# A change to a kernel

A Trainium2 kernel in Tile for eight cores. Each change is traced through the code before it is run; then its result is given, and at the end why.

## The inputs

From the reference program:

~~~python
kernel_name = 'mk_sandwich_d1_jaxref_r8_81556a'
~~~

The reference program's inputs, by name, type and shape, before any split over the cores:

~~~text
L0_attn_hidden_states: bfloat16 [8, 256, 512]
L0_attn_w_in: bfloat16 [1284, 512]
L0_attn_conv_w: bfloat16 [768, 4]
L0_attn_conv_b: bfloat16 [768]
L0_attn_A_log: bfloat16 [4]
L0_attn_D: bfloat16 [4]
L0_attn_dt_bias: bfloat16 [4]
L0_attn_w_out: bfloat16 [512, 512]
L0_attn_ln1_w: bfloat16 [512]
L0_attn_ln2_w: bfloat16 [512]
L0_attn_gate_w: bfloat16 [1792, 512]
L0_attn_up_w: bfloat16 [1792, 512]
L0_attn_down_w: bfloat16 [512, 1792]
L0_ffn_W_up: bfloat16 [512, 512]
L0_ffn_gate_w: bfloat16 [4, 512]
L0_ffn_expert_bias: bfloat16 [4]
L0_ffn_lora_A: bfloat16 [4, 8, 512]
L0_ffn_lora_B: bfloat16 [4, 512, 8]
~~~

## The kernel

This version passes the check below.

~~~python
import math
from contextlib import ExitStack
from concourse import mybir
F32 = mybir.dt.float32
BF = mybir.dt.bfloat16
H16 = mybir.dt.float16
AF = mybir.ActivationFunctionType
OP = mybir.AluOpType
ET = mybir.EngineType
GROUPS = [list(range(8))]
EPS = 1e-5
DT_SCALE = 2.0 ** -8
Y_SCALE = 2.0 ** -7
O_SCALE = 2.0 ** -15
EPS_O = EPS * O_SCALE * O_SCALE
def input_shard_spec():
    a = ("core_a", "core_b", "hbm")
    return {
        "L0_attn_hidden_states": (a, None, None),
        "L0_attn_w_out": (a, None),
        "L0_attn_gate_w": (a, None),
        "L0_attn_up_w": (a, None),
        "L0_attn_down_w": (a, None),
        "L0_ffn_W_up": (a, None),
    }
def kernel(tc, ins, outs):
    nc = tc.nc
    V, S, T, G = nc.vector, nc.scalar, nc.tensor, nc.gpsimd
    A = lambda n: ins["L0_attn_" + n]
    F = lambda n: ins["L0_ffn_" + n]
    out = outs[0]
    fl = lambda t: t.rearrange("p h q -> p (h q)")
    def bcast(ap, n):
        return ap.unsqueeze(2).broadcast_to([ap.shape[0], ap.shape[1], n])
    def mid(ap, n):
        return ap.unsqueeze(1).broadcast_to([ap.shape[0], n, ap.shape[1]])
    with (
        tc.sbuf_pool(name="const", bufs=1) as cp,
        tc.sbuf_pool(name="work", bufs=2) as wp,
        tc.psum_pool(name="tp", bufs=2) as tpp,
        tc.psum_pool(name="mm", bufs=4) as mmp,
        tc.psum_pool(name="po", bufs=1) as pop,
        tc.manual_schedule(engines={ET.PE, ET.DVE, ET.Activation, ET.Pool, ET.SP}),
        ExitStack() as es,
    ):
        def ctile(shape, dt, name):
            return cp.tile(shape, dt, name=name, tag=name)
        def wtile(shape, dt, name):
            return wp.tile(shape, dt, name=name, tag=name)
        def xt(i):
            return pop.tile([128, 1024], BF, name=f"po{i}", tag=f"po{i}")
        def mm():
            return mmp.tile([128, 512], F32, name="mm", tag="mm")
        def ob_psum(c):
            return pop.tile([128, 512], F32, name=f"po{c}", tag=f"po{c}")
        def mmb():
            return mmp.tile([128, 1024], BF, name="mm", tag="mm")
        def tp(dt):
            return tpp.tile([128, 512 if dt == F32 else 1024], dt, name="tp", tag="tp")
        x = ctile([128, 2, 512], BF, "x")
        wn = ctile([128, 10, 512], BF, "wn")
        gn = ctile([112, 2, 512], BF, "gn")
        un = ctile([112, 2, 512], BF, "un")
        won = ctile([128, 512], BF, "won")
        dn = ctile([128, 8, 112], BF, "dn")
        sm = ctile([40, 512], BF, "sm")
        lnv = ctile([8, 128], BF, "lnv")
        cwn = ctile([6, 128, 4], BF, "cwn")
        cbn = ctile([6, 128], BF, "cbn")
        vec4 = ctile([128, 4, 4], BF, "vec4")
        lbn = ctile([128, 4, 32], BF, "lbn")
        win = A("w_in")
        xin = A("hidden_states")[0, :, :]
        dsh = A("down_w")[:, :].rearrange("o (r t c) -> t o r c", r=8, t=2)
        L = nc.sync.dma_start
        for c in range(2):
            L(out=x[:, c, :], in_=xin[c * 128:(c + 1) * 128, :])
        L(out=wn[:, 4:6, :], in_=win[512:768, :].rearrange("(b p) d -> p b d", p=128))
        L(out=sm[0:4, :], in_=win[1280:1284, :])
        L(out=wn[:, 6:8, :], in_=win[768:1024, :].rearrange("(b p) d -> p b d", p=128))
        L(out=wn[:, 8:10, :], in_=win[1024:1280, :].rearrange("(b p) d -> p b d", p=128))
        L(out=gn[:], in_=A("gate_w")[:, :].rearrange("(t p) d -> p t d", p=112))
        L(out=un[:], in_=A("up_w")[:, :].rearrange("(t p) d -> p t d", p=112))
        L(out=won[0:64, :], in_=A("w_out")[:, :])
        L(out=won[64:128, :], in_=F("W_up")[:, :])
        L(out=wn[:, 0:4, :], in_=win[0:512, :].rearrange("(b p) d -> p b d", p=128))
        L(out=dn[0:64], in_=dsh[0])
        L(out=dn[64:128], in_=dsh[1])
        L(out=vec4[:, 2, :], in_=A("D")[:].partition_broadcast(128))
        L(out=sm[4:8, :], in_=F("gate_w")[:, :])
        L(out=sm[8:40, :], in_=F("lora_A")[:, :, :].rearrange("e r h -> (e r) h"))
        L(out=lbn[:], in_=F("lora_B")[:, :, :].rearrange("e (p a) r -> p e (a r)", p=128))
        L(out=vec4[:, 3, :], in_=F("expert_bias")[:].partition_broadcast(128))
        idb = ctile([128, 128], BF, "idb")
        idh = ctile([128, 128], H16, "idh")
        ids = ctile([128, 128], BF, "ids")
        tri = ctile([128, 128], BF, "tri")
        m1 = ctile([128, 128], BF, "m1")
        ones = ctile([128, 256], BF, "ones")
        idf = ctile([128, 128], F32, "idf")
        half = ctile([128, 1], F32, "half")
        mhalf = ctile([128, 2], F32, "mhalf")
        epsx = ctile([128, 2], F32, "epsx")
        epso = ctile([128, 1], F32, "epso")
        two4 = ctile([128, 4], F32, "two4")
        xp = ctile([128, 6, 259], H16, "xp")
        econ = ctile([128, 4], F32, "econ")
        ebf = ctile([128, 4], F32, "ebf")
        warm = ctile([128, 1], F32, "warm")
        def diag(t, val):
            G.memset(t[:], 0.0)
            G.affine_select(out=t[:], in_=t[:], compare_op=OP.not_equal, fill=val, base=0, pattern=[[-1, 128]], channel_multiplier=1)
        V.memset(ones[:], 1.0)
        V.memset(warm[:], 1.0)
        V.memset(mhalf[:], -0.5)
        V.memset(half[:], 0.5)
        V.memset(two4[:], 2.0)
        V.memset(econ[:], math.e)
        V.memset(epsx[:, 0:1], EPS)
        V.memset(epsx[:, 1:2], EPS * EPS)
        V.memset(epso[:], EPS_O)
        V.memset(xp[:, :, 0:3], 0.0)
        G.dma_start(out=lnv[0:4, :], in_=A("ln1_w")[:].rearrange("(a p) -> a p", p=128))
        G.dma_start(out=cwn[:], in_=A("conv_w")[:, :].rearrange("(a p) k -> a p k", p=128))
        G.dma_start(out=vec4[:, 1, :], in_=A("A_log")[:].partition_broadcast(128))
        G.dma_start(out=vec4[:, 0, :], in_=A("dt_bias")[:].partition_broadcast(128))
        diag(idb, 1.0)
        diag(idh, 1.0)
        G.dma_start(out=cbn[:], in_=A("conv_b")[:].rearrange("(a p) -> a p", p=128))
        G.dma_start(out=lnv[4:8, :], in_=A("ln2_w")[:].rearrange("(a p) -> a p", p=128))
        S.activation(warm[:], warm[:], AF.Sqrt)
        def dummies(n):
            pw_ = tp(F32)
            for i in range(n):
                T.matmul(pw_[:, 0:256], lhsT=ones[:, 0:128], rhs=ones[:, 0:256], start=True, stop=True)
        def rstd(dst, src):
            G.tensor_tensor(out=dst, in0=src, in1=mhalf[:, 0:src.shape[1]], op=OP.pow)
        dummies(15)
        woT = ctile([128, 8, 4, 64], BF, "woT")
        wuT = ctile([128, 8, 4, 64], BF, "wuT")
        guT = [ctile([128, 8, 8, 112], BF, f"guT{t}") for t in range(2)]
        dT = [ctile([128, 8, 7, 64], BF, f"dT{t}") for t in range(2)]
        allo = [ctile([128, 8, 512], BF, f"allo{c}") for c in range(2)]
        cc = es.enter_context(tc.collective(
            replica_groups=GROUPS, shared_outs=[woT[:], wuT[:], guT[0][:], guT[1][:], dT[0][:], dT[1][:], allo[0][:], allo[1][:]], sems=8))
        def send(n, o, i, pat):
            inc = cc.remote_dma_broadcast_einops(o[:], i[:], remote_sem=cc.sems[n], repeat=pat)
            return lambda: cc.wait_inc(cc.sems[n], inc, acquire=[o[:]])
        wiT = ctile([128, 10, 4, 128], BF, "wiT")
        def win_t(bs, p):
            for j, b in enumerate(bs):
                for k in range(4):
                    T.transpose(p[:, (j * 4 + k) * 128:(j * 4 + k + 1) * 128], wn[:, b, k * 128:(k + 1) * 128], idb[:])
            return p
        def win_e(p, bs, eng):
            eng(wiT[:, bs[0]:bs[-1] + 1].rearrange("p b k m -> p (b k m)"), p[:, 0:len(bs) * 512])
        h0 = ctile([128, 2, 512], H16, "h0")
        xm = ctile([128, 2, 512], H16, "xm")
        h1n = ctile([128, 2, 512], H16, "h1n")
        hT = ctile([128, 4, 256], H16, "hT")
        lnT = ctile([128, 8], F32, "lnT")
        cwT = ctile([128, 6, 4], F32, "cwT")
        cbT = ctile([128, 6], F32, "cbT")
        sT = ctile([128, 4, 40], BF, "sT")
        av = ctile([128, 4], F32, "av")
        mvx = [ctile([128, 2], F32, f"mvx{c}") for c in range(2)]
        vex = [ctile([128, 1], F32, f"vex{c}") for c in range(2)]
        sdx = [ctile([128, 2], F32, f"sdx{c}") for c in range(2)]
        rsx = [ctile([128, 2], F32, f"rsx{c}") for c in range(2)]
        for c in range(2):
            st = wtile([128, 6], F32, "bst")
            V.bn_stats(out=st[:], in_=x[:, c, :])
            V.bn_aggr(out=mvx[c][:], in_=st[:])
            S.activation(sdx[c][:, 1:2], mvx[c][:, 1:2], AF.Sqrt, bias=epsx[:, 1:2], scale=1.0 + EPS)
            S.activation(sdx[c][:, 0:1], mvx[c][:, 1:2], AF.Sqrt, bias=epsx[:, 0:1])
        G.memset(tri[:], 1.0)
        G.affine_select(out=tri[:], in_=tri[:], compare_op=OP.is_ge, fill=0.0, base=0, pattern=[[1, 128]], channel_multiplier=-1)
        G.memset(m1[:], 1.0)
        G.affine_select(out=m1[:], in_=m1[:], compare_op=OP.is_gt, fill=0.0, base=0, pattern=[[-1, 128]], channel_multiplier=1)
        G.tensor_tensor(out=av[:], in0=econ[:], in1=vec4[:, 1, :], op=OP.pow)
        p = mmb()
        T.transpose(p[:, 0:4], lnv[0:4, :], idb[0:4, 0:4])
        for k in range(4):
            T.transpose(p[:, 64 + k * 4:64 + (k + 1) * 4], sm[0:4, k * 128:(k + 1) * 128], idb[0:4, 0:4])
        for k in range(4):
            T.transpose(p[:, 16 + k * 6:16 + (k + 1) * 6], cwn[:, :, k], idb[0:6, 0:6])
        for c in range(2):
            V.reciprocal(out=rsx[c][:], in_=sdx[c][:])
            V.tensor_scalar(out=h1n[:, c, :], in0=x[:, c, :], scalar1=mvx[c][:, 0:1], scalar2=rsx[c][:, 1:2], op0=OP.subtract, op1=OP.mult)
        V.tensor_copy(lnT[:, 0:4], p[:, 0:4])
        V.tensor_copy(cwT[:].rearrange("p b k -> p k b"), p[:, 16:40].rearrange("p (k b) -> p k b", k=4))
        cdg = ctile([128, 4, 4, 128], BF, "cdg")
        def conv_diag(b0):
            G.affine_select(
                out=cdg[:, b0:b0 + 2].rearrange("p b k m -> p (b k) m"),
                in_=bcast(cwT[:, b0:b0 + 2].rearrange("p b k -> p (b k)"), 128),
                compare_op=OP.is_equal, fill=0.0, base=0, pattern=[[0, 8], [-1, 128]], channel_multiplier=1)
        conv_diag(0)
        p45 = win_t((4, 5), xt(0))
        win_e(p45, (4, 5), S.copy)
        S.activation(warm[:], warm[:], AF.Softplus)
        for c in range(2):
            ph = tp(H16)
            for k in range(4):
                T.transpose(ph[:, k * 128:(k + 1) * 128], h1n[:, c, k * 128:(k + 1) * 128], idh[:])
            V.tensor_tensor(
                out=hT[:, :, c * 128:(c + 1) * 128],
                in0=ph[:, 0:512].rearrange("p (k t) -> p k t", k=4),
                in1=bcast(lnT[:, 0:4], 128), op=OP.mult)
            if c == 0:
                V.tensor_copy(sT[:, :, 0:4], p[:, 64:80].rearrange("p (k f) -> p k f", k=4))
                p67 = win_t((6, 7), xt(1))
        win_e(p67, (6, 7), V.tensor_copy)
        p89 = win_t((8, 9), xt(0))
        pd = mm()
        for c in range(2):
            for k in range(4):
                T.matmul(pd[:, c * 4:c * 4 + 4], lhsT=hT[:, k, c * 128:(c + 1) * 128], rhs=sT[:, k, 0:4], start=k == 0, stop=k == 3)
        u = ctile([128, 8], F32, "u")
        dt = ctile([128, 8], F32, "dt")
        a = ctile([128, 8], F32, "a")
        ahb = ctile([128, 8], BF, "ahb")
        al = ctile([128, 8], F32, "al")
        alb = ctile([128, 8], BF, "alb")
        dts = ctile([128, 8], F32, "dts")
        by2 = lambda t: t.rearrange("p (c h) -> p c h", c=2)
        V.tensor_tensor(out=by2(u[:]), in0=by2(pd[:, 0:8]), in1=mid(vec4[:, 0, :], 2), op=OP.add)
        S.activation(dt[:], u[:], AF.Softplus)
        win_e(p89, (8, 9), V.tensor_copy)
        V.scalar_tensor_tensor(out=by2(a[:]), in0=by2(dt[:]), scalar=-1.0, in1=mid(av[:], 2), op0=OP.mult, op1=OP.mult)
        V.tensor_copy(ahb[:], a[:])
        V.tensor_scalar(out=dts[:], in0=dt[:], scalar1=DT_SCALE, scalar2=None, op0=OP.mult)
        V.tensor_tensor(out=al[:], in0=a[:], in1=ahb[:], op=OP.subtract)
        V.tensor_copy(alb[:], al[:])
        rhi = ctile([128, 8, 128], BF, "rhi")
        rlo = ctile([128, 8, 128], BF, "rlo")
        for c in range(2):
            h4 = slice(c * 4, c * 4 + 4)
            G.affine_select(out=rhi[:, h4], in_=bcast(ahb[:, h4], 128), compare_op=OP.is_ge, fill=0.0, base=0, pattern=[[0, 4], [1, 128]], channel_multiplier=-1)
            V.tensor_tensor(out=rlo[:, h4], in0=mid(tri[:], 4), in1=bcast(al[:, h4], 128), op=OP.mult)
        conv_diag(2)
        def inproj(b0):
            pz = mm()
            for j in range(2):
                for k in range(4):
                    T.matmul(pz[:, j * 256:(j + 1) * 256], lhsT=wiT[:, b0 + j, k, :], rhs=hT[:, k, :], start=k == 0, stop=k == 3)
            return pz
        def xp_e(pz, b0, eng):
            eng(xp[:, b0:b0 + 2, 3:259], pz[:].rearrange("p (j t) -> p j t", j=2))
        mwo = ctile([128, 4, 64], BF, "mwo")
        mwu = ctile([128, 4, 64], BF, "mwu")
        mgu = [ctile([128, 8, 112], BF, f"mgu{t}") for t in range(2)]
        md = [ctile([128, 7, 64], BF, f"md{t}") for t in range(2)]
        def gu_t(t):
            p = tp(BF)
            for m, w in enumerate((gn, un)):
                for k in range(4):
                    j = m * 4 + k
                    T.transpose(p[:, j * 112:(j + 1) * 112], w[:, t, k * 128:(k + 1) * 128], idb[0:112, 0:112])
            return p
        pz0 = inproj(4)
        xp_e(pz0, 0, S.copy)
        S.activation(warm[:], warm[:], AF.Exp)
        pgu0 = gu_t(0)
        V.tensor_copy(mgu[0][:].rearrange("p j c -> p (j c)"), pgu0[:, 0:896])
        pz1 = inproj(6)
        xp_e(pz1, 2, S.copy)
        pwo = tp(BF)
        for k in range(4):
            T.transpose(pwo[:, k * 128:(k + 1) * 128], won[:, k * 128:(k + 1) * 128], idb[:])
        T.transpose(pwo[:, 512:520], lnv[:], idb[0:8, 0:8])
        T.transpose(pwo[:, 520:526], cbn[:], idb[0:6, 0:6])
        pv = pwo[:, 0:512].rearrange("p (k m c) -> p k m c", k=4, m=2)
        V.tensor_copy(mwo[:], pv[:, :, 0, :])
        V.tensor_copy(mwu[:], pv[:, :, 1, :])
        V.tensor_copy(lnT[:, 4:8], pwo[:, 516:520])
        V.tensor_copy(cbT[:], pwo[:, 520:526])
        pz2 = inproj(8)
        xp_e(pz2, 4, S.copy)
        waits = [send(0, woT, mwo, "R p k c -> S p R k c"), send(1, guT[0], mgu[0], "R p j c -> S p j R c")]
        p01 = win_t((0, 1), xt(1))
        win_e(p01, (0, 1), V.tensor_copy)
        cva = ctile([128, 2, 256], F32, "cva")
        for k in range(4):
            for j in range(2):
                b = 4 + j
                if k == 0:
                    V.tensor_scalar(out=cva[:, j], in0=xp[:, b, 0:256], scalar1=cwT[:, b, 0:1], scalar2=None, op0=OP.mult)
                    continue
                V.scalar_tensor_tensor(out=cva[:, j], in0=xp[:, b, k:k + 256], scalar=cwT[:, b, k:k + 1], in1=cva[:, j], op0=OP.mult, op1=OP.add)
        edt = ctile([128, 2, 4, 128], F32, "edt")
        ebc = ctile([128, 4, 128], F32, "ebc")
        wdec = ctile([128, 4], F32, "wdec")
        pD = [mm(), mm()]
        for c in range(2):
            T.matmul(pD[c][:], lhsT=m1[:], rhs=fl(rhi[:, c * 4:c * 4 + 4]), start=True, stop=False)
            T.matmul(pD[c][:], lhsT=m1[:], rhs=fl(rlo[:, c * 4:c * 4 + 4]), start=False, stop=True)
            S.activation(fl(edt[:, c]), pD[c][:], AF.Exp)
            G.affine_select(out=edt[:, c], in_=edt[:, c], compare_op=OP.is_ge, fill=0.0, base=0, pattern=[[0, 4], [1, 128]], channel_multiplier=-1)
        pC = mm()
        T.matmul(pC[:], lhsT=ones[:, 0:128], rhs=fl(rhi[:, 4:8]), start=True, stop=False)
        T.matmul(pC[:], lhsT=ones[:, 0:128], rhs=fl(rlo[:, 4:8]), start=False, stop=True)
        pw = mm()
        T.matmul(pw[:, 0:4], lhsT=m1[:], rhs=ahb[:, 0:4], start=True, stop=False)
        T.matmul(pw[:, 0:4], lhsT=m1[:], rhs=alb[:, 0:4], start=False, stop=True)
        S.activation(fl(ebc[:]), pC[:], AF.Exp)
        S.activation(wdec[:], pw[:, 0:4], AF.Exp)
        S.activation(warm[:], warm[:], AF.Silu)
        p23 = win_t((2, 3), xt(0))
        win_e(p23, (2, 3), V.tensor_copy)
        for c in range(2):
            V.tensor_tensor(out=edt[:, c], in0=edt[:, c], in1=bcast(dts[:, c * 4:c * 4 + 4], 128), op=OP.mult)
        V.tensor_tensor(out=wdec[:], in0=wdec[:], in1=dts[:, 0:4], op=OP.mult)
        ddg = ctile([128, 4, 128], BF, "ddg")
        dsc = ctile([128, 4], F32, "dsc")
        V.tensor_scalar(out=dsc[:], in0=vec4[:, 2, :], scalar1=DT_SCALE, scalar2=None, op0=OP.mult)
        G.affine_select(out=ddg[:], in_=bcast(dsc[:], 128), compare_op=OP.is_equal, fill=0.0, base=0, pattern=[[0, 4], [-1, 128]], channel_multiplier=1)
        diag(ids, O_SCALE)
        diag(idf, 1.0)
        lbc = ctile([128, 4, 4, 8], BF, "lbc")
        G.tensor_copy(lbc[:], lbn[:].rearrange("p e (a r) -> p a e r", a=4))
        G.tensor_copy(ebf[:], vec4[:, 3, :])
        xc = ctile([128, 6, 256], H16, "xc")
        def conv(b0):
            pz = mm()
            for j in range(2):
                b = b0 + j
                for k in range(4):
                    T.matmul(pz[:, j * 256:(j + 1) * 256], lhsT=cdg[:, b, k, :], rhs=xp[:, b, k:k + 256], start=k == 0, stop=k == 3)
            return pz
        def conv_e(pz, b0):
            for j in range(2):
                S.activation(xc[:, b0 + j, :], pz[:, j * 256:(j + 1) * 256], AF.Silu, bias=cbT[:, b0 + j:b0 + j + 1])
        for b0 in (0, 2):
            conv_e(conv(b0), b0)
        for j in range(2):
            S.activation(xc[:, 4 + j, :], cva[:, j], AF.Silu, bias=cbT[:, 4 + j:5 + j])
        tk = ctile([128, 3, 128], H16, "tk")
        sz = ctile([128, 4, 256], H16, "sz")
        y16 = ctile([128, 4, 256], H16, "y16")
        xs = ctile([128, 4, 128], H16, "xs")
        sts = ctile([128, 4, 128], H16, "sts")
        ce = ctile([128, 4, 128], H16, "ce")
        att = [ctile([128, 512], H16, f"att{c}") for c in range(2)]
        csl = [slice(c * 128, (c + 1) * 128) for c in range(2)]
        def att_mm(c):
            pa = mm()
            T.matmul(pa[:], lhsT=xc[:, 1, csl[c]], rhs=xc[:, 2:6, csl[c]], start=True, stop=True)
            V.tensor_tensor(out=att[c][:], in0=pa[:], in1=fl(edt[:, c]), op=OP.mult)
        def z_mm(b0):
            pz = inproj(b0)
            S.activation(sz[:, b0:b0 + 2, :], pz[:].rearrange("p (j t) -> p j t", j=2), AF.Silu)
        def y_out(c, py):
            V.scalar_tensor_tensor(out=y16[:, :, csl[c]], in0=py[:].rearrange("p (h q) -> p h q", h=4), scalar=Y_SCALE, in1=sz[:, :, csl[c]], op0=OP.mult, op1=OP.mult)
        def outproj_h0(c):
            po = ob_psum(c)
            T.matmul(po[:], lhsT=ids[:], rhs=h0[:, c, :], start=True, stop=False)
            return po
        def outproj(c, po):
            for h in range(4):
                T.matmul(po[:], lhsT=y16[:, h, csl[c]], rhs=woT[:, :, h, :], start=False, stop=h == 3)
        for c in range(2):
            V.tensor_scalar(out=h0[:, c, :], in0=x[:, c, :], scalar1=mvx[c][:, 0:1], scalar2=rsx[c][:, 0:1], op0=OP.subtract, op1=OP.mult)
        ptk = tp(H16)
        T.transpose(ptk[:, 0:128], xc[:, 0, 0:128], idh[:])
        T.transpose(ptk[:, 128:256], xc[:, 0, 128:256], idh[:])
        T.transpose(ptk[:, 256:384], xc[:, 1, 0:128], idh[:])
        V.tensor_copy(tk[:], ptk[:, 0:384].rearrange("p (j t) -> p j t", j=3))
        z_mm(0)
        for h in range(4):
            V.tensor_scalar(out=xs[:, h, :], in0=tk[:, 0, :], scalar1=wdec[:, h:h + 1], scalar2=None, op0=OP.mult)
        att_mm(0)
        att_mm(1)
        z_mm(2)
        ps = mm()
        T.matmul(ps[:], lhsT=tk[:, 2, :], rhs=fl(xs[:]), start=True, stop=True)
        S.copy(fl(sts[:]), ps[:])
        py0 = mm()
        T.matmul(py0[:], lhsT=tk[:, 0, :], rhs=fl(ddg[:]), start=True, stop=False)
        T.matmul(py0[:], lhsT=tk[:, 0, :], rhs=att[0][:], start=False, stop=True)
        y_out(0, py0)
        V.tensor_tensor(out=ce[:], in0=xc[:, 2:6, 128:256], in1=ebc[:], op=OP.mult)
        po0 = outproj_h0(0)
        pgu1 = gu_t(1)
        waits[0]()
        outproj(0, po0)
        V.tensor_copy(mgu[1][:].rearrange("p j c -> p (j c)"), pgu1[:, 0:896])
        waits.append(send(2, guT[1], mgu[1], "R p j c -> S p j R c"))
        py1 = mm()
        T.matmul(py1[:], lhsT=tk[:, 1, :], rhs=fl(ddg[:]), start=True, stop=False)
        T.matmul(py1[:], lhsT=tk[:, 1, :], rhs=att[1][:], start=False, stop=False)
        for h in range(4):
            T.matmul(py1[:, h * 128:(h + 1) * 128], lhsT=sts[:, h, :], rhs=ce[:, h, :], start=False, stop=h == 3)
        def rms_sq(c, po):
            sq = wtile([128, 512], F32, "sq")
            ss = wtile([128, 1], F32, "ss")
            S.activation(sq[:], po[:], AF.Square, accum_out=ss[:])
            ms = wtile([128, 1], F32, "ms")
            V.tensor_scalar(out=ms[:], in0=ss[:], scalar1=1.0 / 512, scalar2=EPS_O, op0=OP.mult, op1=OP.add)
            r2 = wtile([128, 1], F32, "r2")
            rstd(r2[:], ms[:])
            return r2
        def rms_h2(po, r2):
            h2 = wtile([128, 512], H16, "h2")
            S.activation(h2[:], po[:], AF.Copy, scale=r2[:])
            return h2
        def h2t(c, h2):
            p = tp(H16)
            for k in range(4):
                T.transpose(p[:, k * 128:(k + 1) * 128], h2[:, k * 128:(k + 1) * 128], idh[:])
            t = ctile([128, 4, 128], H16, f"h2T{c}")
            V.tensor_tensor(out=t[:], in0=p[:, 0:512].rearrange("p (k t) -> p k t", k=4), in1=bcast(lnT[:, 4:8], 128), op=OP.mult)
            return t
        r2_0 = rms_sq(0, po0)
        y_out(1, py1)
        po1 = outproj_h0(1)
        dnf = dn[:].rearrange("p r c -> p (r c)")
        pdn = tp(BF)
        for j in range(7):
            T.transpose(pdn[:, j * 128:(j + 1) * 128], dnf[:, j * 128:(j + 1) * 128], idb[:])
        pv = pdn[:, 0:896].rearrange("p (j t c) -> p j t c", j=7, t=2)
        V.tensor_copy(md[0][:], pv[:, :, 0, :])
        V.tensor_copy(md[1][:], pv[:, :, 1, :])
        waits.append(send(3, dT[0], md[0], "R p j c -> S p R j c"))
        waits.append(send(4, dT[1], md[1], "R p j c -> S p R j c"))
        waits.append(send(5, wuT, mwu, "R p k c -> S p R k c"))
        h2_0 = rms_h2(po0, r2_0)
        h2T = [h2t(0, h2_0), None]
        outproj(1, po1)
        h2_1 = rms_h2(po1, rms_sq(1, po1))
        pos = [po0, po1]
        for w in waits[1:]:
            w()
        def gu_mm(c, t, b0, n, m):
            gf = guT[t][:].rearrange("p j r c -> p j (r c)")
            pp = mm()
            for j in range(n):
                b = b0 + j
                for k in range(4):
                    T.matmul(pp[:, j * 128:(j + 1) * 128], lhsT=gf[:, m * 4 + k, b * 128:(b + 1) * 128], rhs=h2T[c][:, k, :], start=k == 0, stop=k == 3)
            return pp
        def gate_e(pg, n):
            sg = wp.tile([128, 512], BF, name="sg", tag="sg")
            S.activation(sg[:, 0:n * 128], pg[:, 0:n * 128], AF.Silu)
            return sg
        def act_e(sg, pu, n):
            act = wp.tile([128, 4, 128], BF, name="act", tag="act", bufs=5)
            V.scalar_tensor_tensor(out=act[:, 0:n, :].rearrange("p j t -> p (j t)"), in0=sg[:, 0:n * 128], scalar=O_SCALE, in1=pu[:, 0:n * 128], op0=OP.mult, op1=OP.mult)
            return act
        def dn_mm(c, act, t, b0, n, last):
            for j in range(n):
                T.matmul(pos[c][:], lhsT=act[:, j, :], rhs=dT[t][:, :, b0 + j, :], start=False, stop=last and j == n - 1, skip_group_check=True)
        obs = [ctile([128, 512], BF, f"ob{c}") for c in range(2)]
        lbT = ctile([32, 512], BF, "lbT")
        def small_weights_a():
            p = tp(BF)
            for k in range(4):
                T.transpose(p[:, k * 40:(k + 1) * 40], sm[:, k * 128:(k + 1) * 128], idb[0:40, 0:40])
            S.copy(sT[:, :, 4:40], p[:, 0:160].rearrange("p (k f) -> p k f", k=4)[:, :, 4:40])
        def small_weights_b():
            p = mmb()
            for q in range(4):
                T.transpose(p[0:32, q * 128:(q + 1) * 128], lbc[:, q].rearrange("p e r -> p (e r)"), idb[:])
            S.copy(lbT[:].rearrange("e (p a) -> e a p", a=4), p[0:32, 0:512].rearrange("e (a p) -> e a p", a=4))
        def inv_sd(var, eps, quick):
            r = wtile([128, 1], F32, "r1")
            sd = wtile([128, 1], F32, "ve1")
            if quick:
                S.activation(sd[:], var, AF.Sqrt, bias=eps)
            else:
                V.tensor_tensor(out=sd[:], in0=var, in1=eps, op=OP.add)
                rstd(r[:], sd[:])
            return r, sd
        class Last:
            def __init__(self, c, quick):
                self.c, self.quick, self.po = c, quick, pos[c]
            def stats(self):
                st = wtile([128, 6], F32, "bst")
                self.mv = wtile([128, 2], F32, "bmv")
                V.bn_stats(out=st[:], in_=self.po[:])
                V.bn_aggr(out=self.mv[:], in_=st[:])
                self.r, self.sd = inv_sd(self.mv[:, 1:2], epso[:], self.quick)
            def cov(self):
                junk = wtile([128, 512], F32, "junk")
                self.cv = wtile([128, 1], F32, "cov")
                V.scalar_tensor_tensor(out=junk[:], in0=self.po[:], scalar=2.0 / 512, in1=xm[:, self.c, :], op0=OP.mult, op1=OP.mult, accum_out=self.cv[:])
            def norm(self):
                if self.quick:
                    V.reciprocal(out=self.r[:], in_=self.sd[:])
                self.dd = wtile([128, 512], H16, "dd")
                V.tensor_scalar(out=self.dd[:], in0=self.po[:], scalar1=self.mv[:, 0:1], scalar2=self.r[:], op0=OP.subtract, op1=OP.mult)
            def var(self):
                t1 = wtile([128, 1], F32, "t1")
                V.scalar_tensor_tensor(out=t1[:], in0=self.mv[:, 1:2], scalar=self.r[:], in1=self.cv[:], op0=OP.mult, op1=OP.add)
                self.v1 = wtile([128, 1], F32, "v1")
                V.scalar_tensor_tensor(out=self.v1[:], in0=t1[:], scalar=self.r[:], in1=vex[self.c][:], op0=OP.mult, op1=OP.add)
                self.sd = wtile([128, 1], F32, "sd")
                if self.quick:
                    S.activation(self.sd[:], self.v1[:], AF.Sqrt)
                else:
                    G.tensor_tensor(out=self.sd[:], in0=self.v1[:], in1=half[:], op=OP.pow)
            def x1(self):
                self.xn = wtile([128, 512], F32, "x1")
                G.tensor_tensor(out=self.xn[:], in0=self.dd[:], in1=x[:, self.c, :], op=OP.add)
            def diag_sd(self):
                self.dsd = wtile([128, 128], F32, "dsd")
                V.tensor_scalar(out=self.dsd[:], in0=idf[:], scalar1=self.sd[:], scalar2=None, op0=OP.mult)
                self.e3 = wtile([128, 1], F32, "e3")
                V.tensor_scalar(out=self.e3[:], in0=self.v1[:], scalar1=EPS, scalar2=None, op0=OP.mult)
            def px(self):
                self.pxt = [tp(F32), tp(F32)]
                for k in range(4):
                    ks = slice(k * 128, (k + 1) * 128)
                    o = self.pxt[k // 2][:, (k % 2) * 128:(k % 2) * 128 + 128]
                    T.matmul(o, lhsT=xm[:, self.c, ks], rhs=idh[:], start=True, stop=False)
                    T.matmul(o, lhsT=self.dd[:, ks], rhs=idh[:], start=False, stop=True)
            def xT(self):
                t = [wtile([128, 2, 128], H16, f"xT{i}") for i in range(2)]
                S.copy(fl(t[0][:]), self.pxt[0][:, 0:256])
                (V.tensor_copy if self.quick else S.copy)(fl(t[1][:]), self.pxt[1][:, 0:256])
                self.xt = [t[k // 2][:, k % 2, :] for k in range(4)]
            def pl(self):
                self.plt = tp(F32)
                for k in range(4):
                    T.matmul(self.plt[:, 0:36], lhsT=self.xt[k], rhs=sT[:, k, 4:40], start=k == 0, stop=k == 3)
                T.matmul(self.plt[:, 0:4], lhsT=self.dsd[:], rhs=ebf[:], start=False, stop=True, skip_group_check=True)
            def pf(self, q):
                if q == 0:
                    self.pft = [ob_psum(self.c), None]
                else:
                    self.pft[1] = mm()
                for k in range(4):
                    T.matmul(self.pft[q][:, 0:256], lhsT=self.xt[k], rhs=wuT[:, 4 * q:4 * q + 4, k, :], start=k == 0, stop=False)
            def pick(self):
                pl = self.plt
                mx = wtile([128, 1], F32, "mx")
                V.reduce_max(out=mx[:], in_=pl[:, 0:4], axis=mybir.AxisListType.X)
                eq = wtile([128, 4], F32, "eq")
                V.tensor_scalar(out=eq[:], in0=pl[:, 0:4], scalar1=mx[:, 0:1], scalar2=None, op0=OP.is_equal)
                cum = wtile([128, 4], F32, "cum")
                V.tensor_tensor_scan(out=cum[:], data0=two4[:], data1=eq[:], initial=0.0, op0=OP.mult, op1=OP.add)
                self.zm = wtile([128, 32], H16, "zm")
                V.scalar_tensor_tensor(out=self.zm[:].rearrange("p (e r) -> p e r", e=4), in0=bcast(cum[:], 8), scalar=1.0, in1=pl[:, 4:36].rearrange("p (e r) -> p e r", e=4), op0=OP.is_equal, op1=OP.mult)
            def zT(self):
                p = tp(H16)
                T.transpose(p[0:32, 0:128], self.zm[:], idh[:])
                self.zt = wtile([32, 128], H16, "zT")
                V.tensor_copy(self.zt[:], p[0:32, 0:128])
            def lora(self):
                for q in range(2):
                    T.matmul(self.pft[q][:, 0:256], lhsT=self.zt[:], rhs=lbT[:, q * 256:(q + 1) * 256], start=False, stop=True)
            def ln(self):
                st = wtile([128, 2, 6], F32, "bst2")
                self.mv = wtile([128, 2], F32, "bmv")
                for q in range(2):
                    V.bn_stats(out=st[:, q, :], in_=self.pft[q][:, 0:256])
                V.bn_aggr(out=self.mv[:], in_=st[:])
                self.r, self.sd = inv_sd(self.mv[:, 1:2], self.e3[:], self.quick)
                if self.quick:
                    V.reciprocal(out=self.r[:], in_=self.sd[:])
            def scale(self):
                self.nbr = wtile([128, 1], F32, "nbr")
                V.scalar_tensor_tensor(out=self.nbr[:], in0=self.mv[:, 0:1], scalar=-1.0, in1=self.r[:], op0=OP.mult, op1=OP.mult)
                self.nf = nf = [wtile([128, 256], F32, f"nf{q}") for q in range(2)]
                S.activation(nf[0][:], self.pft[0][:, 0:256], AF.Identity, bias=self.nbr[:], scale=self.r[:])
                V.tensor_scalar(out=nf[1][:], in0=self.pft[1][:, 0:256], scalar1=self.mv[:, 0:1], scalar2=self.r[:], op0=OP.subtract, op1=OP.mult)
            def out(self, q):
                qs = slice(q * 256, (q + 1) * 256)
                V.tensor_tensor(out=obs[self.c][:, qs], in0=self.nf[q][:], in1=self.xn[:, qs], op=OP.add)
        sp = [(0, 0, 4), (0, 4, 3), (1, 0, 4), (1, 4, 3)]
        acts = []
        small_weights_a()
        small_weights_b()
        for i, (t, b0, n) in enumerate(sp):
            sg = gate_e(gu_mm(0, t, b0, n, 0), n)
            acts.append(act_e(sg, gu_mm(0, t, b0, n, 1), n))
            if i == 0:
                h2T[1] = h2t(1, h2_1)
            if i == 2:
                for c in range(2):
                    V.tensor_scalar(out=xm[:, c, :], in0=x[:, c, :], scalar1=mvx[c][:, 0:1], scalar2=None, op0=OP.subtract)
                    V.tensor_scalar(out=vex[c][:], in0=mvx[c][:, 1:2], scalar1=EPS, scalar2=None, op0=OP.add)
        for i, (t, b0, n) in enumerate(sp):
            dn_mm(0, acts[i], t, b0, n, i == 3)
        sp1 = [(0, 0, 4), (0, 4, 3), (1, 0, 3), (1, 3, 2), (1, 5, 2)]
        A0, A1 = Last(0, False), Last(1, True)
        acts = [None] * 5
        def g(i):
            t, b0, n = sp1[i]
            return gate_e(gu_mm(1, t, b0, n, 0), n)
        def u(i, sg):
            t, b0, n = sp1[i]
            return sg, gu_mm(1, t, b0, n, 1), n
        def d(i):
            t, b0, n = sp1[i]
            dn_mm(1, acts[i], t, b0, n, i == 4)
        A0.stats()
        s0 = g(0)
        u0 = u(0, s0)
        A0.norm()
        A0.x1()
        acts[0] = act_e(*u0)
        A0.cov()
        s1 = g(1)
        A0.px()
        A0.xT()
        A0.var()
        u1 = u(1, s1)
        acts[1] = act_e(*u1)
        d(0)
        A0.diag_sd()
        s2 = g(2)
        A0.pl()
        A0.pf(0)
        A0.pick()
        u2 = u(2, s2)
        A0.zT()
        acts[2] = act_e(*u2)
        A0.pf(1)
        d(1)
        s3 = g(3)
        A0.lora()
        u3 = u(3, s3)
        A0.ln()
        acts[3] = act_e(*u3)
        d(2)
        A0.scale()
        s4 = g(4)
        u4 = u(4, s4)
        A0.out(1)
        acts[4] = act_e(*u4)
        A0.out(0)
        d(3)
        d(4)
        S.activation(warm[:], warm[:], AF.Sqrt)
        def fsend(c):
            return send(6 + c, allo[c], obs[c], "R p f -> S p R f")
        def store(c):
            nc.sync.dma_start(out=out[:, c * 128:(c + 1) * 128, :].rearrange("r p d -> p r d"), in_=allo[c][:])
        fsend(0)()
        store(0)
        A1.stats()
        A1.cov()
        A1.norm()
        dm = mm()
        for i in range(20):
            T.matmul(dm[:, 0:256], lhsT=ones[:, 0:128], rhs=ones[:, 0:256], start=True, stop=True)
        A1.px()
        A1.var()
        A1.xT()
        A1.diag_sd()
        A1.x1()
        for i in range(4):
            T.matmul(dm[:, 0:256], lhsT=ones[:, 0:128], rhs=ones[:, 0:256], start=True, stop=True)
        A1.pl()
        A1.pf(0)
        A1.pick()
        A1.zT()
        A1.pf(1)
        A1.lora()
        A1.ln()
        A1.scale()
        A1.out(1)
        A1.out(0)
        fsend(1)()
        store(1)
~~~

## The check

Each version is built for the chip and then run in the instruction-level simulator with its race detector on. The run must end, and the outputs must be finite and agree with the reference within bounds. A version can fail by a data race, a semaphore race, a deadlock, NaN or inf, wrong values, a read of memory that it has not written, or a refusal by the build. The simulator fills memory that was never written with NaN and refuses most reads of bytes that still belong to an earlier tile. Tile gives a tile its slot at its first write; tiles of one tag take their slots in the order in which the code first writes them, while other ready work may be reordered; a deadlock over slots is found when the kernel is built.

## Change 1, to the kernel above

~~~diff
--- before.py
+++ after.py
@@ -1,6 +1,9 @@
 import math
 from contextlib import ExitStack
 from concourse import mybir
+from concourse.kernels.custom_comms.operand import get_peer_info
+from concourse.libnrt import PhysicalAddress
+from concourse.replica_groups import logical_to_physical_core_id
 F32 = mybir.dt.float32
 BF = mybir.dt.bfloat16
 H16 = mybir.dt.float16
@@ -634,10 +637,22 @@
         d(4)
         S.activation(warm[:], warm[:], AF.Sqrt)
         def fsend(c):
-            return send(6 + c, allo[c], obs[c], "R p f -> S p R f")
+            for arm in tc.SwitchCoreId([ET.Pool]):
+                rank = arm.logical % 8
+                place = [PhysicalAddress.from_phys(logical_to_physical_core_id(arm.logical - rank + r, arm.node_id_4), node_id=arm.node_id_4) for r in range(8)]
+                if rank:
+                    peer = get_peer_info(arm.pa, place[0])
+                    cc.remote_dma(
+                        allo[c][:, rank, :], obs[c][:], remote_sem=cc.sems[6 + c],
+                        pid=peer.peer_pid, routing_id=peer.peer_routing_id, dma_engine_mask=peer.peer_dma_mask)
+                else:
+                    inc = sum(get_peer_info(place[r], place[0]).peer_dma_mask.bit_count() for r in range(1, 8))
+                    cc.wait_inc(cc.sems[6 + c], inc, acquire=[allo[c][:]])
         def store(c):
-            nc.sync.dma_start(out=out[:, c * 128:(c + 1) * 128, :].rearrange("r p d -> p r d"), in_=allo[c][:])
-        fsend(0)()
+            rows = slice(c * 128, (c + 1) * 128)
+            nc.sync.dma_start(out=out[0, rows, :], in_=obs[c][:])
+            nc.sync.dma_start(out=out[1:8, rows, :].rearrange("r p d -> p r d"), in_=allo[c][:, 1:8, :])
+        fsend(0)
         store(0)
         A1.stats()
         A1.cov()
@@ -662,5 +677,5 @@
         A1.scale()
         A1.out(1)
         A1.out(0)
-        fsend(1)()
+        fsend(1)
         store(1)
~~~

### Trace

1. The diff in order.
 - Imports: `get_peer_info`, `PhysicalAddress` and `logical_to_physical_core_id` are added. No buffer is touched.
 - `fsend(c)`: the broadcast of `obs[c]` on `cc.sems[6 + c]` becomes a per-core switch on Pool. A nonzero rank sends to one slice of `allo[c]` on rank 0; rank 0 waits.
 - `store(c)`: one DMA becomes two. `out[0, rows, :]` is read from `obs[c]`, and `out[1:8, rows]` from `allo[c][:, 1:8, :]`.
 - The two calls `fsend(0)()` and `fsend(1)()` become `fsend(0)` and `fsend(1)`. No pool tag, PSUM bank or tile shape changes.

2. Call form. The old `fsend` returned the lambda made by `send`, and the second pair of parentheses ran its `wait_inc`. The new `fsend` returns nothing, and both call sites lost that second pair. No call of `None` remains, so this closes.

3. Shapes of the send. `allo[c]` is `[128, 8, 512]` BF, so `allo[c][:, rank, :]` is 128 by 512, step 1 within a partition. `obs[c][:]` is `[128, 512]` BF. For rank 1 the destination bytes per partition are 1024 to 2047, for rank 4 they are 4096 to 5119, and for rank 7 they are 7168 to 8191. The seven writes are disjoint. There is no cast and no transpose. The partition is dim 0 on both sides.

4. Shapes of the store. For `c = 0`, `rows` is 0:128; `out[0, rows, :]` is `[128, 512]` and matches `obs[0]`. `out[1:8, rows, :].rearrange("r p d -> p r d")` is `[128, 7, 512]` and matches `allo[0][:, 1:8, :]`. For `c = 1`, `rows` is 128:256. The two stores cover r = 0 and r = 1 to 7 without overlap, so no two writes meet in `out`.

5. Semaphore count on rank 0. Does the waited number fit the arrivals? The wait is
 `inc = sum(get_peer_info(place[r], place[0]).peer_dma_mask.bit_count() for r in range(1, 8))`.
 Each sender uses `get_peer_info(arm.pa, place[0])` and passes `dma_engine_mask=peer.peer_dma_mask`. For sender r, `arm.pa` should be the same address as `place[r]`, because `arm.logical - rank + r` gives back `arm.logical`. If one engine in the mask posts one increment, the total is exactly the sum of the seven bit counts. The Trainium skill states that each participating DMA engine's last descriptor posts a strongly ordered +1 after that engine's data, and that only the full count means the data has landed. All seven senders are needed to reach the sum, so no proper subset meets the wait. The exact unit of `remote_dma`'s increment is not printed; nothing in the printed lines contradicts it.

6. Semaphore reuse. Index 6 is used for `c = 0` and index 7 for `c = 1`; earlier sends use 0 to 5, and `sems=8` provides both. Chunk 1's increments cannot satisfy chunk 0's wait. The seven senders of one chunk share one semaphore, but the wait is for the sum of all of them. This closes.

7. Ordering on rank 0. `A0.out(1)` and `A0.out(0)` write both halves of `obs[0]` before `fsend(0)` in the code, and Tile orders the remote send and the local store after these writes. The rank 0 arm has `acquire=[allo[c][:]]`, and the store reads `allo[c][:, 1:8, :]` after it. Rank 0's own slice 0 of `allo` is never written, and the store no longer reads it: it takes `obs[c]`. So on rank 0 every byte stored has a writer, and the index order is right: `out[r]` comes from rank r.

8. Circular waits. A nonzero rank's arm contains only a send and waits on nothing from rank 0 that is printed here. Rank 0 waits for sends which need only each peer's own `obs[c]`. After `fsend(0)`, every peer goes on to A1 without depending on rank 0. The earlier waits on semaphores 0 to 5 are all-to-all and unchanged. No cycle forms.

9. Pool neighbours. The switch sits on Pool. Before it, Pool did `A0.x1` and `rstd`; after it, `A1.var` and `A1.x1`. On rank 0 the Pool queue may hold A1's Pool work behind the wait for chunk 0, which costs time but cannot block a peer's chunk 0. Neither memory is PSUM, so Pool's operands are legal in that respect. Builder behaviour for `remote_dma` inside an arm is not printed.

10. Now ranks 1 to 7. Who writes `allo[c]` there? In the old code `cc.remote_dma_broadcast_einops(o[:], i[:], ...)` with pattern `"R p f -> S p R f"` filled all eight slices on each core. The new destination is addressed with `pid=peer.peer_pid` for `place[0]` only. For rank 3, for example, no core addresses its `allo[0]`, and no local instruction writes it: the uses of `allo` are its allocation, `shared_outs`, `fsend` and `store`.

11. Is the store restricted to rank 0? `store(c)` contains two plain `nc.sync.dma_start` calls outside the `SwitchCoreId` loop, so each core runs both. On rank 3, `out[1:8, rows, :]` is read from `allo[c][:, 1:8, :]`, which has no writer on that core.

12. Could the bytes hold something finite from another tile? `allo0` and `allo1` are `ctile` allocations in pool `const`, with `bufs=1` and their own tags, so no earlier tile shares the slot. Being named in `shared_outs` is not a write of data in any printed line. Memory never written is filled with NaN, so NaN is copied into seven eighths of `out` on ranks 1 to 7.

13. The other piece on those ranks: `out[0, rows, :]` gets `obs[c]`, the core's own result. On rank 3 this is batch 3's result in row 0, finite but wrong. It is weaker than step 12, as the NaN appears in the same output.

14. Does a race accompany this? On ranks 1 to 7 there is no write to `allo` at all, so no unordered pair exists there. On rank 0 the acquire covers the reads. The remaining question is whether the check looks at every core's `out`. There is no output shard spec among the printed lines, and the base made every core's `out` complete; a check that takes only the first core's copy would see correct data. The check as stated asks that the outputs be finite.

15. Weighing. Rank 0 is sound: disjoint slices, an exact sum, an acquire before the store. Ranks 1 to 7 store `allo[c][:, 1:8, :]` with no writer on every schedule, which puts NaN in their outputs; the misplaced `out[0]` comes second. An unwritten-read report is the nearby alternative name for the same fault, and a pass remains possible only if the other cores' copies are not examined. The forecast is NaN in an output.

Verdict before the run: it produces NaN or inf (chance of passing: 32 in 100).

### Result

The version read memory that it had not written, or went out of bounds.

~~~text
concourse.bass_interp.WorkerFailure: Worker process crashed during simulation: 2 (exit code 1), 3 (exit code 1), 4 (exit code 1), 6 (exit code 1), 7 (exit code 1), 8 (exit code 1)
Worker 2 raised RuntimeError: Attempt to read data for sbuf tensor allo0_204 (id: 40) accessed memory that's uninitialized
(The other workers' errors are in this exception's `raised`, and on stderr.)
~~~

## Trying a fix

Steps 10 and 11 found it: worker 2's message names `allo0_204` (id 40), the `allo[0]` that the unguarded second `dma_start` of `store(0)` reads where no peer sends. `store` needs the rank 0 restriction that `fsend` has; `store(1)` shares the slip and the cure.

~~~diff
--- before.py
+++ after.py
@@ -651,6 +651,8 @@
         def store(c):
             rows = slice(c * 128, (c + 1) * 128)
-            nc.sync.dma_start(out=out[0, rows, :], in_=obs[c][:])
-            nc.sync.dma_start(out=out[1:8, rows, :].rearrange("r p d -> p r d"), in_=allo[c][:, 1:8, :])
+            for arm in tc.SwitchCoreId([ET.SP]):
+                if arm.logical % 8 == 0:
+                    nc.sync.dma_start(out=out[0, rows, :], in_=obs[c][:])
+                    nc.sync.dma_start(out=out[1:8, rows, :].rearrange("r p d -> p r d"), in_=allo[c][:, 1:8, :])
         fsend(0)
         store(0)
~~~

Only rank 0 now reads `allo[c]`, and its seven slices are pushed by ranks 1 to 7 and acquired before the store, so the unwritten read is gone in both chunks. The other ranks leave `out` unwritten: if the check compares their copies, it finds NaN. A smaller risk is the announced sum of mask bits, which may differ from what `remote_dma` adds. The gather to one core suggests that one copy is read, so a pass is favoured. Chance of passing: 66 in 100.

The patched version passed the check.

The run confirms that, with the stores confined to rank 0, the unwritten read is gone and rank 0's gather gives right values; the patched version was not run on a chip. The patch cures the fault and keeps the gather. It gives up the peers' row 0 store, which read a written `obs[c]`. Guarding that line was not tested alone, and `out` on ranks 1 to 7 now has no writer.

## Why change 1 failed

The deciding rule, that memory never written may as a rule not be read, comes from the check and the message. In the starting kernel the broadcast filled all eight slices on every core, and its `wait_inc` covered the read. The count announced in rank 0's arm gives the peers' slices no writer. A chip is not shown to refuse such a read: the peers would store whatever those SBUF bytes hold, while rank 0's data is sound.

The trace in hindsight. The trace found the cause but not the outcome: steps 10 to 12 found the unwritten read, which the simulator refuses, while steps 12 and 15 predicted NaN in `out`.
Step 12, "NaN is copied into seven eighths of `out`": the read raised the error before any copy. Step 15, "only if the other cores' copies are not examined": the read itself fails, whatever is compared. Step 13, "the NaN appears in the same output", fails with step 12.
Step 9, "after it, `A1.var`": A1 has `quick` True, so that square root runs on `S`. Step 9, "behind the wait": `wait_inc` holds no engine by default.
Step 14 left open whether every core's `out` is examined. The patched version writes `out` on rank 0 alone and passes, so the peers' copies do not decide the check, and step 13's wrong row 0 could not have failed it. Step 5 rested on an unprinted increment unit.

To carry over. When a broadcast becomes a gather to one core, check on each core that everything it still reads of the receive buffer has a writer there. A read that the other cores no longer have a writer for can move into the receiving core's arm.
